# A change to a kernel

A Trainium2 kernel in raw Bass. Each change is traced through the code before it is run; then its result is given, and at the end why.

## The inputs

From the reference program:

~~~python
kernel_name = 'mk_conv_attn_hybrid_d2_conv_nhwc256_r2_70dcaf'
~~~

The reference program's inputs, by name, type and shape:

~~~text
x: float32 [32, 32, 32, 128]
L0_conv_Wq: float32 [128, 128]
L0_conv_bq: float32 [128]
L0_conv_Wk: float32 [128, 128]
L0_conv_bk: float32 [128]
L0_conv_Wv: float32 [128, 128]
L0_conv_bv: float32 [128]
L0_conv_Wo: float32 [128, 128]
L0_conv_bo: float32 [128]
L0_conv_logit_scale: float32 [8, 1, 1]
L0_conv_cpb_w1: float32 [256, 2]
L0_conv_cpb_b1: float32 [256]
L0_conv_cpb_w2: float32 [8, 256]
L1_attn_Wqkv: float32 [128, 384]
L1_attn_Wproj: float32 [128, 128]
L1_attn_bproj: float32 [128]
L1_ffn_gate_w: float32 [128, 8]
L1_ffn_gate_b: float32 [8]
L1_ffn_W1: float32 [8, 128, 256]
L1_ffn_b1: float32 [8, 256]
L1_ffn_W2: float32 [8, 256, 128]
L1_ffn_b2: float32 [8, 128]
~~~

## The kernel

This version passes the check below. Parts that the changes do not touch are left out, as marked.

~~~python
from contextlib import ExitStack
import concourse.bass as bass
import itertools
import numpy as np
from concourse import mybir
P = 128
IMAGES, SIDE, D = 32, 32, 128
TOKENS = SIDE * SIDE
TILES = TOKENS // P
ROWS = P // SIDE
HALF = TOKENS // 2
WS, SHIFT = 8, 4
WTOK = WS * WS
WINDOWS = TOKENS // WTOK
HA, DA = 8, 16
PAIRS = HA // 2
HB, DB = 4, 32
RG = 4
RADIUS = 32
E, HID = 8, 256
CH = HID // P
TOP = 2
# ... lines 23 to 25 left out
PASSES = IMAGES + 3
REL = 2 * WS - 1
GROUPS = (7, 7, 6, 5, 4, 3)
SLOTS = 512
SUB = SLOTS // P
PART = 1
ROOM = PART * SLOTS
KEPT = 16
MOST = max(GROUPS) * TOKENS
REGION = MOST + SLOTS
# ... lines 36 to 60 stand in the diff
F32 = mybir.dt.float32
F32R = mybir.dt.float32r
BF16 = mybir.dt.bfloat16
I32 = mybir.dt.int32
U32 = mybir.dt.uint32
# ... lines 66 to 74 left out
CONST = {}
def _columns():
    at = 0
# ... lines 78 to 90 left out
        a, _ = CONST[name]
# ... lines 92 to 129 left out
    table = tbl[::-1].T.astype(np.float32)
# ... lines 131 to 142 left out
        self.group, self.first = group, first
        self.members = [(m, first + m, k) for m, k in enumerate(tiles)]
        self.end = first + len(tiles)
def plan():
    group_of, last_image = [], []
    for g, size in enumerate(GROUPS):
        group_of += [g] * size
        last_image.append(len(group_of) - 1)
# ... lines 151 to 157 stand in the diff
    last_tile = [max(p.end for p in pairs if p.group == g) for g in range(len(GROUPS))]
    slots, sums, ends, u, s = [], [], {}, 0, 0
    for i in range(PASSES):
        here = [None] * SLOTS_PER_PASS
        for n in range(SLOTS_PER_PASS):
            if u == len(pairs) or i >= PASSES - FREE_PASSES:
                continue
            ready = last_image[pairs[u].group] + 4
            if i > ready or (i == ready and n > 0):
                here[n] = u
                ends[pairs[u].group] = i
# ... lines 169 to 177 stand in the diff
        sums.append(took)
    return group_of, last_image, pairs, last_tile, slots, sums, list(range(u, len(pairs))), s
def hybrid_kernel(nc, x, wq, bq, wk, bk, wv, bv, wo, bo, logit_scale, cpb_w1, cpb_b1, cpb_w2,
# ... lines 181 to 187 stand in the diff
    col_pieces = (((0, SIDE - SHIFT), (SHIFT, SIDE)), ((SIDE - SHIFT, SIDE), (0, SHIFT)))
    IO_DMAS = ROWS * len(col_pieces)
    group_of, last_image, pairs, last_tile, slots, sums, tail, first_tail_sum = plan()
    with ExitStack() as ctx:
        def sb(name, shape, dt=F32):
            return ctx.enter_context(nc.sbuf_tensor(name, shape, dt))
        def bank(name):
            return ctx.enter_context(nc.psum_tensor(name, [P, HALF], F32))
        def sem(name):
            return ctx.enter_context(nc.semaphore(name))
        k = sb("k_consts", [P, CONST_WIDTH])
        def const(name, rows=P):
            a, b = CONST[name]
            return k[0:rows, a:b]
# ... lines 202 to 215 left out
        bias_a = sb("bias_a", [P, 4, HA, WTOK])
# ... lines 217 to 225 left out
        v_a = sb("v_a", [P, WINDOWS, P])
# ... lines 227 to 241 left out
        xn_c = [sb(f"xn_c{n}", [P, TILES, ROW_W]) for n in range(2)]
        xt_c = sb("xt_c", [P, TOKENS])
        lg = sb("lg", [P, TILES, E])
        pr = sb("pr", [P, TILES, E])
        col_c = sb("col_c", [P, 3, TILES])
        cmp_c = [sb(f"cmp_c{n}", [P, TILES, E, E]) for n in range(2)]
        rank_c = sb("rank_c", [P, TILES, E])
        chosen16 = sb("chosen16", [P, TILES + 1, E], BF16)
        cmp_flat = [part[:, :, :, :].rearrange("p t e f -> p (t e f)") for part in cmp_c]
        xn_b = cmp_flat[1].rearrange("p (t d) -> p t d", t=4)
        choice, picked = (cmp_flat[0][:, 128 * n:128 * n + 128].rearrange("p (n t e) -> p n t e", n=TOP, t=TILES)
# ... lines 253 to 259 stand in the diff
        need_tiles = sb("need_tiles", [1, E])
# ... lines 261 to 268 stand in the diff
        wk_b = [sb(f"wk_e{n}", [P, PART, PACK_W])[:, :, :] for n in range(4)]
        xs_b += [flat[:, 0:MOVES * ROW_W].rearrange("p (n j w) -> p n j w", n=PART, j=SUB) for flat in kk_flat]
        wk_b += [flat[:, MOVES * ROW_W:MOVES * ROW_W + PART * PACK_W].rearrange("p (n w) -> p n w", n=PART) for flat in kk_flat]
        xe = sb("xe", [P, 2, ROOM])
# ... lines 273 to 283 stand in the diff
        row_rest = xe[:, 1, 0:2 * P].rearrange("p (n d) -> p n d", n=2)
        cw1_s = yo[0:2, 0, 0:HID // D, :].rearrange("p j d -> p (j d)")
# ... lines 286 to 288 left out
        yg_flat = yg[:, :, :, :].rearrange("p a j d -> p (a j d)")
# ... lines 290 to 295 stand in the diff
        pt_sb = [sb("pt_sb_a", [P, 4, P]), sb("pt_sb_b", [P, 4, P])]
# ... lines 297 to 301 left out
        T, O = bank_to[:, 0, :], bank_to[:, 1, :]
# ... lines 303 to 305 left out
        loaded, table_loaded = sem("loaded"), sem("table_loaded")
# ... lines 307 to 313 stand in the diff
        xr_in = [sem("xr_in_0"), sem("xr_in_1")]
        gn = sem("gn")
        xt_a_ready = sem("xt_a_ready")
        qk_ready, qk_sb, sq_ready, ss_ready, ln_ready, rn_ready, qn_ready, av_ready, av_sb = (
            sem(n) for n in ("qk_ready", "qk_sb", "sq_ready", "ss_ready", "ln_ready", "rn_ready", "qn_ready",
                             "av_ready", "av_sb"))
        outa_ready, outb_ready = sem("outa_ready"), sem("outb_ready")
        ln_b, ln_c = sem("ln_b"), sem("ln_c")
        xt_b_ready, xt_c_ready = sem("xt_b_ready"), sem("xt_c_ready")
        bq_ready, bk_ready, bv_ready, bq_sb, bk_sb, bv_sb = (
            sem(n) for n in ("bq_ready", "bk_ready", "bv_ready", "bq_sb", "bk_sb", "bv_sb"))
        gate = sem("gate")
        two = ("a", "b")
        s_ready, s_added, s_max, s_sub, p_ready, pt_ready, pt_copied, o_ready, o_norm = (
            [sem(f"{n}_{w}") for w in two] for n in ("s_ready", "s_added", "s_max", "s_sub", "p_ready", "pt_ready",
                                                     "pt_copied", "o_ready", "o_norm"))
# ... lines 330 to 343 stand in the diff
                eng.wait_ge(s, v)
        def need_half(eng, s, image, h, per, kth):
            if image >= IMAGES:
                eng.wait_ge(s, 2 * IMAGES * per)
            elif image >= 0 and (2 * image + 1 - h) * per + kth > 0:
                eng.wait_ge(s, (2 * image + 1 - h) * per + kth)
# ... lines 350 to 352 left out
        def after(eng, s, v):
            if v > 0:
                eng.wait_ge(s, v)
        def on(image):
            return 0 <= image < IMAGES
# ... lines 358 to 371 left out
        TAIL_FIRST = pairs[tail[0]].first if tail else pairs[-1].end
        def buffer_of(q):
            if q < TAIL_FIRST:
                return q % 4, q // 4 + 1
            r = q - TAIL_FIRST
            b = 4 + r % 6 if r % 6 < 2 else (TAIL_FIRST + r % 6 - 2) % 4
            before = (TAIL_FIRST + 3 - b) // 4 if b < 4 else 0
            return b, before + r // 6 + 1
        tail_sums, late_sums, at = [[] for _ in tail], [], -1
# ... lines 381 to 399 stand in the diff
        loads = [(wq_s[:], wq), (wk_s[:], wk), (wv_s[:], wv), (wo_s[:], wo),
                 (wqkv_s[:], w_qkv), (wp_s[:], w_proj), (gw_s[:], gate_w),
                 (cols[:, 0:1], bq), (cols[:, 1:2], bk), (cols[:, 2:3], bv), (cols[:, 3:4], logit_scale),
                 (row_b, b_proj.to_broadcast([P, P])), (bo_s, bo.to_broadcast([P, P])),
                 (gb_s[:], gate_b.to_broadcast([P, E]))]
        RELS, UNFOLDED, BIASED, SPLIT = 7, 8, 9, 17
        def load_pair(eng, u):
            pair = pairs[u]
            side, tiles = pair.group % XSIDES, table[pair.group % TABLES]
            if u == 0 or pairs[u - 1].group != pair.group:
# ... lines 410 to 413 left out
                for e in range(E):
                    row = eng.value_load(tiles[0:1, 2 * MAX_TILES + e:2 * MAX_TILES + e + 1],
                                        min_val=0, max_val=BUFFER - SLOTS)
                    rows = x_sorted[side].ap()[bass.ds(row, SLOTS), :].rearrange("(p j) d -> p (j d)", p=P)
                    here = spare[SLOTS * e:SLOTS * e + SLOTS, :].rearrange("(p j) d -> p (j d)", p=P)
                    eng.dma_start(rows, here).then_inc(zeroed, 16)
                eng.wait_ge(zeroed, 16 * (SPARE_DMAS + E * (pair.group + 1)))
            for m, q, kth in pair.members:
# ... lines 422 to 425 left out
                for h in range(PART):
                    at = kth + h
                    row = eng.value_load(tiles[0:1, at:at + 1], min_val=0, max_val=BUFFER - SLOTS)
                    expert = eng.value_load(tiles[0:1, MAX_TILES + at:MAX_TILES + at + 1], min_val=0, max_val=E - 1)
                    rows = x_sorted[side].ap()[bass.ds(row, SLOTS), :].rearrange("(p j) d -> p (j d)", p=P)
# ... lines 431 to 434 left out
        def _(sp):
            for dst, src in table_loads:
                sp.dma_start(dst, src).then_inc(table_loaded, 16)
            def load_image(f):
                for r in range(ROWS):
                    for (p0, p1), (c0, c1) in col_pieces:
                        sp.dma_start(xin[SIDE * r + p0:SIDE * r + p1, :, :], x_rolled[f, r, c0:c1, :, :]).then_inc(x_in, 16)
            def load_residual(a, h):
                need_half(sp, ln_b, a - 1, h, LN_STEPS, 1)
                tiles = slice(4 * h, 4 * h + 4)
                for r in range(ROWS):
# ... lines 446 to 481 stand in the diff
            sp.wait_ge(setup, RELS)
            sp.dma_start(scratch.ap(), rel_s).then_inc(bias_io, 16)
# ... lines 484 to 499 stand in the diff
                    need(sp, xt_a_ready, f, 1, 1)
                    load_image(f + 1)
                if on(c):
# ... lines 503 to 514 stand in the diff
                if on(c):
                    spill(c, 0)
                if first:
                    store_image(first[0])
                if len(first) > 1:
                    bring_back(first[1])
            for s in sums[PASSES - 1][1:]:
                store_image(s)
            for u in tail[0:2]:
# ... lines 524 to 531 stand in the diff
                    bring_back(c)
                while at <= last_image[g]:
# ... lines 534 to 540 stand in the diff
            pe.wait_ge(table_loaded, 16 * len(table_loads))
# ... lines 542 to 849 left out
        def _(act):
# ... lines 851 to 920 left out
            def inverse_sums(n, nb):
                lo, hi = (0 if tiled(n) else P), (2 * P if tiled(nb) else P)
# ... lines 923 to 928 left out
                func(sum_inv[:, lo:hi], O[:, 2 * P + lo:2 * P + hi], ACT.Ln).then_inc(sum_logs, 1)
                act.wait_ge(sum_logs, n + 1)
                func(sum_inv[:, lo:hi], sum_inv[:, lo:hi], ACT.Exp, scale=-1.0).then_inc(inverted, 1)
            def slots_copy(pair, banks):
                size = len(pair.members)
# ... lines 934 to 941 stand in the diff
                w = wk_b[buffer_of(q)[0]]
                after(act, y_done, first)
# ... lines 944 to 952 left out
            def step(i, t):
# ... lines 954 to 1042 left out
            for n in range(-1, len(tail)):
                if n >= 0:
                    pair = pairs[tail[n]]
                    for m, q, _ in pair.members:
                        gelu(q, m, pair.first, tail_banks[n % 4])
                if n + 1 < len(tail):
                    slots_copy(pairs[tail[n + 1]], tail_banks[(n + 1) % 4])
                if n >= 0 and n + 2 < len(tail):
                    load_pair(act, tail[n + 2])
# ... lines 1052 to 1057 stand in the diff
                s, m = s_sb[w], mx_s[w]
                shape = [P, (HA, HB)[w], (WTOK, P)[w]]
                pool.tensor_tensor(s[:, :, :], s[:, :, :], m[:, :, None].to_broadcast(shape), ALU.subtract).then_inc(s_sub[w], 1)
# ... lines 1061 to 1099 stand in the diff
                if tiled(n):
                    below_max(0, n)
                if tiled(nb):
                    below_max(1, nb)
                moves(1)
                moves(2)
                steps_done(pool, o_ready[1], nb)
                moves(3)
            for i in range(-1, PASSES):
                if i == IMAGES:
# ... lines 1110 to 1118 stand in the diff
        @block.vector
        def _(dve):
            tt, ts, stt = dve.tensor_tensor, dve.tensor_scalar, dve.scalar_tensor_tensor
            dve.wait_ge(table_loaded, 16 * len(table_loads))
            dve.wait_ge(setup, 1)
            for c in range(CH):
                ts(hid_s[:, c, :], bank_m[:, c, 0:REL * REL], cb1_s[:, c:c + 1], 0.0, ALU.add, ALU.max).then_inc(setup, 1)
# ... lines 1126 to 1186 left out
            def layer_norm_apply(s, n, h, tok, mv, rs, xn):
# ... lines 1188 to 1190 left out
                for t in range(4):
                    ts(xn[:, t, 0:D], tok[:, 4 * h + t, :], rs[:, 1, t:t + 1], rs[:, 2, t:t + 1], ALU.mult, ALU.add).then_inc(s, 1)
            def window_residual(a, h):
                dve.wait_ge(xr_in[h], 16 * IO_DMAS * (a + 1))
                residual(ln_b, a, h, S[0] if h == 0 else S[3], x_res, t1[a % 2], outa_ready)
            def banded_residual(c, h):
                after(dve, t2_out[h], 16 * c)
                residual(ln_c, c, h, S[1], t1[c % 2], t2, outb_ready)
            def tokens_out(c, h):
                if c >= 2:
                    dve.wait_ge(scattered[h], 16 * TILES * (c - 1))
                layer_norm_apply(ln_c, c, h, t2, mv_c, rs_c, xn_c[c % 2][:, 4 * h:4 * h + 4, :])
            def banded_tokens(b, h):
                need_half(dve, xt_b_ready, b, h, 1, 1)
                need_half(dve, bv_ready, b - 1, h, 1, 1)
                dve.tensor_copy(xt_b[:, HALF * h:HALF * h + HALF], S[0] if h else S[2]).then_inc(ln_b, 1)
            def group_norm_stats(f):
                need(dve, gn, f, GN_STEPS, 1)
# ... lines 1209 to 1252 left out
                def step(n):
                    need(dve, gate, d, GATE_STEPS, n)
# ... lines 1255 to 1262 left out
                def step(n):
                    need(dve, gate, d, GATE_STEPS, n)
# ... lines 1265 to 1270 left out
            def gate_ranks(d):
                def step(n):
                    need(dve, gate, d, GATE_STEPS, n)
# ... lines 1274 to 1283 left out
            def gate_places(d):
# ... lines 1285 to 1288 left out
                    start = place[(d - 1) % 2][:, TILES, None, :]
                need(dve, gate, d, GATE_STEPS, 15)
# ... lines 1291 to 1322 stand in the diff
                here = table[g % TABLES]
# ... lines 1324 to 1330 stand in the diff
                tt(over[:, :, :], const("thresholds", 1)[:, None, :].to_broadcast([1, E, THRESHOLDS]),
                   seen[:, :, None].to_broadcast([1, E, THRESHOLDS]), ALU.is_lt).then_inc(tabled, 1)
                step(3)
                dve.tensor_reduce(need_tiles[:, :], over[:, :, :], AX_X, ALU.add).then_inc(tabled, 1)
                step(4)
                tt(below[:, :, :], need_tiles[:, None, :].to_broadcast([1, E, E]),
                   const("upto", 1).rearrange("p (e f) -> p e f", e=E), ALU.mult).then_inc(tabled, 1)
# ... lines 1338 to 1341 left out
                tt(past[:, :, :], upto[:, None, :].to_broadcast(shape), const("tile_index", 1)[:, :, None].to_broadcast(shape),
                   ALU.is_le).then_inc(tabled, 1)
                step(7)
                tt(past_tiles[:, :, :], past[:, :, :], need_tiles[:, None, :].to_broadcast(shape), ALU.mult).then_inc(tabled, 1)
                dve.tensor_reduce(of_expert[:, :], past[:, :, :], AX_X, ALU.add).then_inc(tabled, 1)
                step(8)
                dve.tensor_reduce(skipped[:, :], past_tiles[:, :, :], AX_X, ALU.add).then_inc(tabled, 1)
# ... lines 1349 to 1380 stand in the diff
                if w == 0:
                    ta = tile_of(n)[1]
                    kind = 2 * (ta // 6) + ta % 2
                    tt(s_sb[0][:, :, :].rearrange("p (r h) n -> p r (h n)", h=2), scores,
                       bias_a[:, kind, :, :].rearrange("p (r h) n -> p r (h n)", h=2), ALU.add).then_inc(s_added[0], 1)
# ... lines 1386 to 1405 left out
            def step(i, t):
# ... lines 1407 to 1427 left out
                if back is not None:
# ... lines 1429 to 1436 stand in the diff
                        unit_vectors(a, 1)
# ... lines 1438 to 1468 left out
                        group_norm_apply(f)
                if t == 4:
# ... lines 1471 to 1477 stand in the diff
                    if on(b):
# ... lines 1479 to 1484 stand in the diff
                    if on(f):
                        unit_vectors(f, 2)
# ... lines 1487 to 1490 left out
                        unit_vectors(f, 0)
# ... lines 1492 to 1499 stand in the diff
                        window_residual(a, 1)
                    if on(f):
                        unit_vectors(f, 3)
            for i in range(-1, PASSES):
                for t in range(TILES):
                    step(i, t)
                    if i == -1 and t == 5:
# ... lines 1507 to 1513 stand in the diff
                for m, q, _ in pairs[u].members:
# ... lines 1515 to 1521 left out
def kernel(x, L0_conv_Wq, L0_conv_bq, L0_conv_Wk, L0_conv_bk, L0_conv_Wv, L0_conv_bv, L0_conv_Wo, L0_conv_bo,
# ... lines 1523 to 1526 left out
    col, row = (lambda v: np.asarray(v).reshape(-1, 1)), (lambda v: np.asarray(v).reshape(1, -1))
# ... lines 1528 to 1548 left out
~~~

## The check

Each version is built for the chip and then run in the instruction-level simulator with its race detector on. The run must end, and the outputs must be finite and agree with the reference within bounds. A version can fail by a data race, a semaphore race, a deadlock, NaN or inf, wrong values, a read of memory that it has not written, or a refusal by the build. The simulator fills memory that was never written with NaN and refuses most reads of bytes that still belong to an earlier tile.

## Change 1, to the kernel above

~~~diff
--- before.py
+++ after.py
@@ -36,25 +36,26 @@
 SPARE = E * SLOTS
 BUFFER = E * REGION + SPARE
 THRESHOLDS = MOST // SLOTS
-SURPLUS = E - 1
-MAX_TILES = TOP * MOST // SLOTS + SURPLUS
+MAX_TILES = TOP * MOST // SLOTS + E - 1
 XSIDES = 3
 FREE_PASSES = 1
+YSIDES = 3
+LATE = 3
+IDS, YO = 8, 3
 TABLES = 3
 SPARE_DMAS = XSIDES
-HOME, ROW_W = D, D + 1
-YO, MOVES = 3, PART * SUB
-IDS = 8
-BACK_AT = (((4, 1), (4, 2), (4, 3), (4, 3), (5, 0), (5, 1), (5, 2), (5, 3)),
-           ((6, 1), (6, 2), (6, 3), (7, 1), (7, 2), (7, 3), (8, 0), (8, 1)),
-           ((9, 1), (9, 2), (10, 0), (10, 1), (10, 2), (11, 0), (11, 1), (11, 2)))
-OUT_AT = ((5, 0), (5, 3), (6, 0), (6, 0), (6, 3), (7, 0), (7, 0), (7, 3), (8, 0), (8, 2), (8, 2), (8, 3),
-          (9, 0), (9, 0), (9, 3), (10, 0))
-OUT_ROWS = (4, 5, 6, 7, 0, 1, 2, 3)
+FILLS = BUFFER // TOKENS
+FILLS_PER_PASS = 12
 SLOTS_PER_PASS = 3
 SUMS_PER_PASS = 2
-TWO_SUMS_FROM = 24
+TWO_SUMS = range(24, 30)
 PAIRS_TO_SUM = 3
+HOME, ROW_W = D, D + 1
+MOVES = PART * SUB
+BACK_AT = (((4, 1), (4, 1), (4, 1), (4, 2), (5, 1), (5, 2), (6, 1), (6, 1)),
+           ((6, 2), (7, 1), (7, 1), (7, 2), (8, 1), (8, 1), (8, 2), (9, 1)),
+           ((9, 1), (9, 2), (10, 1), (10, 1), (10, 2), (11, 1), (11, 1), (11, 2)))
+OUT_ROWS = (4, 5, 6, 7, 0, 1, 2, 3)
 B1_AT = 2 * HID
 B2_AT = B1_AT + CH
 PACK_W = B2_AT + D
@@ -151,7 +152,7 @@
     pairs = []
     at = 0
     for g, size in enumerate(GROUPS):
-        tiles = list(range(0, TOP * size * TOKENS // SLOTS + SURPLUS, PART))
+        tiles = list(range(0, TOP * size * TOKENS // SLOTS + E - 1, PART))
         for k in range(0, len(tiles), 2):
             pairs.append(ExpertPair(g, tiles[k:k + 2], at))
             at = pairs[-1].end
@@ -169,9 +170,9 @@
                 u += 1
         slots.append(here)
         took = []
-        while i < PASSES - FREE_PASSES and len(took) < (SUMS_PER_PASS if i >= TWO_SUMS_FROM else 1) and s < IMAGES:
+        while i < PASSES - FREE_PASSES and len(took) < (SUMS_PER_PASS if i in TWO_SUMS else 1) and s < IMAGES:
             g = group_of[s]
-            if u < len(pairs) and pairs[u].group <= g or ends.get(g, PASSES) >= i:
+            if g >= LATE or u < len(pairs) and pairs[u].group <= g or ends.get(g, PASSES) >= i:
                 break
             took.append(s)
             s += 1
@@ -181,7 +182,9 @@
                   w_qkv, w_proj, b_proj, gate_w, gate_b, w_experts, consts, early, rel_table, unfold, spare, out):
     scratch = nc.dram_tensor("rel_bias_scratch", [HA, REL * REL], F32)
     x_sorted = [nc.dram_tensor(f"x_sorted_{n}", [BUFFER, ROW_W], F32) for n in range(XSIDES)]
-    y_tokens = [nc.dram_tensor(f"y_tokens_{g}", [TOP * (size * TOKENS + SPARE), D], F32) for g, size in enumerate(GROUPS)]
+    y_sorted = [nc.dram_tensor(f"y_sorted_{n}", [BUFFER, D], F32) for n in range(YSIDES)]
+    y_tokens = {g: nc.dram_tensor(f"y_tokens_{g}", [TOP * (GROUPS[g] * TOKENS + SPARE), D], F32)
+                for g in range(LATE, len(GROUPS))}
     t2_kept = nc.dram_tensor("t2_kept", [IMAGES, P, TILES * D], F32)
     x_rolled = x.rearrange("a (t r) c d -> a r c t d", r=ROWS)
     out_rolled = out.rearrange("a (t r) c d -> a r c t d", r=ROWS)
@@ -253,7 +256,7 @@
                           for n in range(2))
         place = [sb(f"place{n}", [P, TILES + 1, E]) for n in range(2)]
         place_f = sb("place_f", [P, TOP * TILES])
-        place_i = sb("place_i", [P, 2, TOP * TILES], U32)
+        place_i = sb("place_i", [P, KEPT, TOP * TILES], U32)
         weight = sb("weight", [P, KEPT, TOP * TILES])
         seen = sb("seen", [1, E])
         over = cmp_flat[0][0:1, 0:E * THRESHOLDS].rearrange("p (e n) -> p e n", e=E)
@@ -261,8 +264,8 @@
         below = cmp_flat[0][0:1, E * THRESHOLDS:E * (THRESHOLDS + E)].rearrange("p (e f) -> p e f", e=E)
         upto = sb("upto", [1, E])
         past_tiles, past = (flat[0:1, 0:MAX_TILES * E].rearrange("p (k e) -> p k e", e=E) for flat in cmp_flat)
-        of_expert, skipped, in_region = (here[0:1, :, :].rearrange("p t e -> p (t e)")[:, 0:MAX_TILES]
-                                         for here in (lg, pr, rank_c))
+        of_expert, skipped, in_region, from_row = (
+            cmp_flat[1][0:1, MAX_TILES * (E + n):MAX_TILES * (E + n + 1)] for n in range(4))
         table = [sb(f"table{n}", [1, 2 * MAX_TILES + E], I32) for n in range(TABLES)]
         kk_flat = [kk[:, :, :, :].rearrange("p h a n -> p (h a n)") for kk in kk_a]
         xs_b = [sb(f"xs{n}", [P, PART, SUB, ROW_W])[:, :, :, :] for n in range(4)]
@@ -273,11 +276,10 @@
         hid = sb("hid", [P, 4, ROOM])
         yo = sb("yo", [P, YO, MOVES, D])
         back_to = sb("back_to", [P, IDS, MOVES], U32)
-        yg = sb("yg", [P, 2, TILES * TOP, D])
+        yg = sb("yg", [P, 2, TOP * TILES, D])
         t2_back = sb("t2_back", [P, TILES, D])
-        y_home = [yg[:, n, :, :].rearrange("p (t n) d -> p t n d", n=TOP) for n in range(2)]
-        y_home += [flat.rearrange("p (t n d) -> p t n d", n=TOP, d=D) for flat in (
-            bias_a[:, :, :, :].rearrange("p k h n -> p (k h n)"), v_a[:, :, :].rearrange("p w d -> p (w d)"))]
+        y_room = [yg[:, n, :, :].rearrange("p j d -> p (j d)") for n in range(2)] + [
+            bias_a[:, :, :, :].rearrange("p k h n -> p (k h n)"), v_a[:, :, :].rearrange("p w d -> p (w d)")]
         t2_home = [t2_back[:, :, :]] + [flat.rearrange("p (t d) -> p t d", d=D) for flat in (
             xraw[:, :], xn_a[:, :], sq_a[:, 0:2, :].rearrange("p a n -> p (a n)"))]
         row_a, row_b, bo_s = (xe[:, 0, P * n:P * n + P] for n in range(3))
@@ -290,6 +292,7 @@
         unf_s = yg_flat[0:WS, 0:HA * REL * WS].rearrange("p (y w) -> p y w", w=WS)
         fold_s = yg_flat[0:WS, 1024:1024 + WS * P]
         early_s = yg_flat[:, 2048:2048 + EARLY_WIDTH]
+        zero = t2_back[:, :, :].rearrange("p t d -> p (t d)")
         s_sb = [sb("s_sb_a", [P, HA, WTOK]), sb("s_sb_b", [P, HB, P])]
         mx_s = [sb("mx_a", [P, HA]), sb("mx_b", [P, HB])]
         p_sb = [sb("p_sb_a", [P, 4, P]), sb("p_sb_b", [P, 4, P])]
@@ -307,7 +310,8 @@
         setup = sem("setup")
         scale_capped, rows_split = sem("scale_capped"), sem("rows_split")
         setup_act = sem("setup_act")
-        zeroed = sem("zeroed")
+        blank, zeroed = sem("blank"), sem("zeroed")
+        filled = [sem(f"filled_{n}") for n in range(YSIDES)]
         bias_io = sem("bias_io")
         ready = sem("ready")
         x_in = sem("x_in")
@@ -330,14 +334,15 @@
         sum_logs, inverted = sem("sum_logs"), sem("inverted")
         t2_out, t2_in = [sem("t2_out_0"), sem("t2_out_1")], [sem(f"t2_in_{n}") for n in range(4)]
         scattered, tabled = [sem("scattered_0"), sem("scattered_1")], sem("tabled")
-        second, ids_kept = sem("second"), sem("ids_kept")
+        homes_set, ids_kept = sem("homes_set"), sem("ids_kept")
         tile_in = [sem(f"tile_in_{n}") for n in range(6)]
         tile_t, xe_ready, z_ready, gelu_ready, y_done, yo_ready = (
             sem(n) for n in ("tile_t", "xe_ready", "z_ready", "gelu_ready", "y_done", "yo_ready"))
         y_out = [sem(f"y_out_{n}") for n in range(YO)]
         y_in = [sem(f"y_in_{n}") for n in range(4)]
+        gathered = [sem("gathered_0"), sem("gathered_1")]
         summed, stored = sem("summed"), [sem(f"stored_{n}") for n in range(4)]
-        LN_STEPS, GN_STEPS, GATE_STEPS, TABLE_STEPS, SUM_STEPS = 17, 17, 24, 14, 3
+        LN_STEPS, GN_STEPS, GATE_STEPS, TABLE_STEPS, SUM_STEPS = 17, 17, 23, 14, 3
         def need(eng, s, image, per, kth):
             v = count(image, per, kth)
             if v is not None:
@@ -381,19 +386,29 @@
         for c in range(first_tail_sum, IMAGES):
             at = max([at + 1] + [n + PAIRS_TO_SUM for n, u in enumerate(tail) if pairs[u].group == group_of[c]])
             (tail_sums[at] if at < len(tail) else late_sums).append(c)
-        def home_of(c):
+        first_late = last_image[LATE - 1] + 1
+        late_tile = last_tile[LATE - 1]
+        def room_of(c):
             if c < first_tail_sum:
                 return c % 2, 0
             r = (c - first_tail_sum) % 4
             return (2, 3, first_tail_sum % 2, (first_tail_sum + 1) % 2)[r], (1, 2, 3, 0)[r]
-        homes = [home_of(c) for c in range(IMAGES)]
+        rooms = [room_of(c) for c in range(IMAGES)]
         def y_uses(c):
-            return sum(homes[n][0] == homes[c][0] for n in range(c))
+            return sum(rooms[n][0] == rooms[c][0] for n in range(c))
+        def loads_before(c):
+            return sum(rooms[n][0] == rooms[c][0] for n in range(first_late, c))
         def t2_uses(c):
-            return sum(homes[n][1] == homes[c][1] for n in range(c))
+            return sum(rooms[n][1] == rooms[c][1] for n in range(c))
+        def by_choice(c):
+            flat = y_room[rooms[c][0]]
+            return flat.rearrange("p (n t d) -> p n t d", n=TOP, d=D) if c < first_late else flat.rearrange(
+                "p (t n d) -> p n t d", n=TOP, d=D)
+        def landed(k, done):
+            return sum(16 if q < late_tile else 16 * MOVES for q in range(k, done, YO))
         def tiles_landed(eng, done):
             for k in range(YO):
-                after(eng, y_out[k], 16 * MOVES * ((done + YO - 1 - k) // YO))
+                after(eng, y_out[k], landed(k, done))
         block = ctx.enter_context(nc.Block())
         table_loads = [(tab_s, rel_table), (cw1_s, cpb_w1), (cb1_s[:], cpb_b1),
                        (cw2_s[:], cpb_w2.rearrange("(c p) n -> p c n", p=P)), (fold_s, unfold), (early_s, early), (k[:], consts)]
@@ -446,36 +461,60 @@
                     for (p0, p1), (c0, c1) in col_pieces:
                         sp.dma_start(x_res[SIDE * r + p0:SIDE * r + p1, tiles, :],
                                      x_rolled[a, r, c0:c1, tiles, :]).then_inc(xr_in[h], 16)
+            def store_pair(u):
+                pair = pairs[u]
+                if pair.group >= LATE:
+                    return
+                side, tiles = pair.group % YSIDES, table[pair.group % TABLES]
+                if pair.group >= YSIDES:
+                    sp.wait_ge(summed, SUM_STEPS * (last_image[pair.group - YSIDES] + 1))
+                else:
+                    sp.wait_ge(filled[side], 16 * FILLS)
+                for m, q, kth in pair.members:
+                    sp.wait_ge(yo_ready, q + 1)
+                    for h in range(PART):
+                        row = sp.value_load(tiles[0:1, kth + h:kth + h + 1], min_val=0, max_val=BUFFER - SLOTS)
+                        rows = y_sorted[side].ap()[bass.ds(row, SLOTS), :].rearrange("(p j) d -> p (j d)", p=P)
+                        sp.dma_start(rows, yo[:, q % YO, SUB * h:SUB * h + SUB, :].rearrange("p j d -> p (j d)")
+                                     ).then_inc(y_out[q % YO], 16)
             def spill(c, h):
                 need_half(sp, ln_c, c, h, LN_STEPS, 1)
                 sp.dma_start(t2_kept.ap()[c, :, HALF * h:HALF * h + HALF],
                              t2[:, 4 * h:4 * h + 4, :].rearrange("p t d -> p (t d)")).then_inc(t2_out[h], 16)
             def bring_back(c):
-                home, kept = homes[c]
+                room, kept = rooms[c]
+                if c == 0:
+                    sp.wait_ge(zeroed, 16 * SPARE_DMAS)
+                    for side in range(YSIDES):
+                        sp.wait_ge(filled[side], 16 * FILLS)
                 if c == first_tail_sum:
                     sp.wait_ge(s_added[0], IMAGES * TILES)
                     sp.wait_ge(o_ready[0], IMAGES * TILES)
                     sp.wait_ge(qn_ready, 4 * IMAGES)
                     sp.wait_ge(av_ready, 3 * IMAGES)
                 if t2_uses(c):
-                    sp.wait_ge(summed, SUM_STEPS * (max(n for n in range(c) if homes[n][1] == kept) + 1))
+                    sp.wait_ge(summed, SUM_STEPS * (max(n for n in range(c) if rooms[n][1] == kept) + 1))
                 for h in range(2):
                     sp.wait_ge(t2_out[h], 16 * (c + 1))
                 sp.dma_start(t2_home[kept].rearrange("p t d -> p (t d)"), t2_kept.ap()[c, :, :]).then_inc(t2_in[kept], 16)
-                after(sp, stored[home], 16 * IO_DMAS * y_uses(c))
-                tiles_landed(sp, last_tile[group_of[c]])
-                first = last_image[group_of[c] - 1] + 1 if group_of[c] else 0
-                at = TOP * (SPARE + TOKENS * (c - first))
-                rows = y_tokens[group_of[c]].ap()[at:at + TOP * TOKENS, :]
-                sp.dma_start(y_home[home].rearrange("p t n d -> p (t n d)"),
-                             rows.rearrange("(p r) d -> p (r d)", p=P)).then_inc(y_in[home], 16)
+                if c >= first_late:
+                    g = group_of[c]
+                    after(sp, stored[room], 16 * IO_DMAS * y_uses(c))
+                    tiles_landed(sp, last_tile[g])
+                    at = TOP * (SPARE + TOKENS * (c - last_image[g - 1] - 1))
+                    rows = y_tokens[g].ap()[at:at + TOP * TOKENS, :]
+                    sp.dma_start(y_room[room], rows.rearrange("(p r) d -> p (r d)", p=P)).then_inc(y_in[room], 16)
             def store_image(c):
                 sp.wait_ge(summed, SUM_STEPS * (c + 1))
-                home = homes[c][0]
+                room = rooms[c][0]
                 for r in range(ROWS):
                     for (p0, p1), (c0, c1) in col_pieces:
                         sp.dma_start(out_rolled[c, r, c0:c1, :, :],
-                                     y_home[home][SIDE * r + p0:SIDE * r + p1, :, 0, :]).then_inc(stored[home], 16)
+                                     by_choice(c)[SIDE * r + p0:SIDE * r + p1, 0, :, :]).then_inc(stored[room], 16)
+            def fill(n):
+                side, part = n // FILLS, n % FILLS
+                rows = y_sorted[side].ap()[TOKENS * part:TOKENS * (part + 1), :].rearrange("(p j) d -> p (j d)", p=P)
+                sp.dma_start(rows, zero).then_inc(filled[side], 16)
             load_image(0)
             for dst, src in loads:
                 sp.dma_start(dst, src).then_inc(loaded, 16)
@@ -484,16 +523,19 @@
             sp.wait_ge(bias_io, 16)
             unfolded = bass.AP(scratch, 0, [[1, WS], [REL, HA * REL], [1, WS]])
             sp.dma_start(unf_s, unfolded).then_inc(bias_io, 16)
+            sp.wait_ge(blank, 1)
             for side in range(XSIDES):
                 sp.dma_start(x_sorted[side].ap()[E * REGION:BUFFER, :].rearrange("(p j) d -> p (j d)", p=P),
                              spare[SPARE:2 * SPARE, :].rearrange("(p j) d -> p (j d)", p=P)).then_inc(zeroed, 16)
             for i in range(-1, PASSES):
                 a, b, c, f = i, i - 1, i - 2, i + 1
-                here = slots[i] if i >= 0 else [None] * 3
+                before, here = slots[i - 1] if i > 0 else [None] * 3, slots[i] if i >= 0 else [None] * 3
                 first = sums[i] if i >= 0 else []
                 late = sums[i - 1][1:] if i > 0 else []
                 if on(a):
                     load_residual(a, 1)
+                if before[2] is not None:
+                    store_pair(before[2])
                 if here[1] is not None:
                     load_pair(sp, here[1])
                 if on(f + 1):
@@ -503,12 +545,19 @@
                     spill(c, 1)
                 for s in late:
                     store_image(s)
+                if here[0] is not None:
+                    store_pair(here[0])
                 if first:
                     bring_back(first[0])
                 if here[2] is not None:
                     load_pair(sp, here[2])
                 if on(a):
                     load_residual(a, 0)
+                if here[1] is not None:
+                    store_pair(here[1])
+                if i >= 0:
+                    for n in range(FILLS_PER_PASS * i, min(FILLS_PER_PASS * (i + 1), YSIDES * FILLS)):
+                        fill(n)
                 following = slots[i + 1][0] if i + 1 < PASSES else None
                 if following is not None:
                     load_pair(sp, following)
@@ -524,8 +573,7 @@
                 load_pair(sp, u)
             at = first_tail_sum
             for g in range(group_of[first_tail_sum], len(GROUPS)):
-                here = range(max(first_tail_sum, last_image[g - 1] + 1), last_image[g] + 1)
-                for c in here:
+                for c in range(max(first_tail_sum, last_image[g - 1] + 1), last_image[g] + 1):
                     if c - 4 >= at:
                         store_image(at)
                         at += 1
@@ -534,7 +582,7 @@
                     store_image(at)
                     at += 1
             for n in range(4):
-                sp.wait_ge(stored[n], 16 * IO_DMAS * sum(home == n for home, _ in homes))
+                sp.wait_ge(stored[n], 16 * IO_DMAS * sum(room == n for room, _ in rooms))
         @block.tensor
         def _(pe):
             mm, tr = pe.matmul, pe.transpose
@@ -934,8 +982,8 @@
                 act.wait_ge(tile_t, pair.end)
                 after(act, z_ready, CH * pair.first)
                 func(flat(xe[:, 0:size, :]), flat(banks[:, 0:size, :]), ACT.Copy).then_inc(xe_ready, size)
-                for _, q, _ in pair.members:
-                    after(act, y_out[(q - IDS) % YO], 16 * MOVES * ((q - IDS) // YO + 1))
+                for _, q, _ in pair.members if pair.group >= LATE else ():
+                    after(act, y_out[(q - IDS) % YO], landed((q - IDS) % YO, q - IDS + 1))
                     func(back_to[:, q % IDS, :].rearrange("p (n j) -> p n j", n=PART), xs_b[buffer_of(q)[0]][:, :, :, HOME],
                          ACT.Copy).then_inc(ids_kept, 1)
             def gelu(q, m, first, banks):
@@ -1052,6 +1100,7 @@
         @block.gpsimd
         def _(pool):
             pool.memset(v_a[:, :, :], 0.0).then_inc(setup_act, 1)
+            pool.memset(zero, 0.0).then_inc(blank, 1)
             pool.wait_ge(ready, 3)
             def below_max(w, n):
                 pool.wait_ge(s_max[w], n + 1)
@@ -1061,39 +1110,60 @@
             def scatter(d, n):
                 t, choice = OUT_ROWS[n % TILES], n // TILES
                 pool.wait_ge(gate, GATE_STEPS * (d + 1))
-                if choice:
-                    pool.wait_ge(second, 2 * d + (1 if t >= 4 else 2))
+                if d >= first_late:
+                    pool.wait_ge(homes_set, 3 * (d - first_late) + (1 if not choice else 2 if t >= 4 else 3))
                 if group_of[d] >= XSIDES:
                     pool.wait_ge(tile_t, last_tile[group_of[d] - XSIDES])
                 pool.indirect_dma_start(out=x_sorted[group_of[d] % XSIDES].ap(),
                                         out_offset=bass.IndirectOffsetOnAxis(
-                                            ap=place_i[:, d % 2, TILES * choice + t:TILES * choice + t + 1], axis=0),
+                                            ap=place_i[:, d % KEPT, TILES * choice + t:TILES * choice + t + 1], axis=0),
                                         in_=xn_c[d % 2][:, t, :], in_offset=None).then_inc(scattered[t // 4], 16)
             def scatter_back(u, k):
                 _, q, _ = pairs[u].members[k // MOVES]
                 if k % MOVES == 0:
-                    pool.wait_ge(ids_kept, q + 1)
+                    pool.wait_ge(ids_kept, q - late_tile + 1)
                     pool.wait_ge(yo_ready, q + 1)
                 j = k % MOVES
                 pool.indirect_dma_start(out=y_tokens[pairs[u].group].ap(),
                                         out_offset=bass.IndirectOffsetOnAxis(ap=back_to[:, q % IDS, j:j + 1], axis=0),
                                         in_=yo[:, q % YO, j, :], in_offset=None).then_inc(y_out[q % YO], 16)
+            def gather(c, n):
+                done, side = last_tile[group_of[c]], group_of[c] % YSIDES
+                if n == 0:
+                    tiles_landed(pool, done)
+                    after(pool, stored[c % 2], 16 * IO_DMAS * (c // 2))
+                pool.indirect_dma_start(out=yg[:, c % 2, n, :], out_offset=None, in_=y_sorted[side].ap(),
+                                        in_offset=bass.IndirectOffsetOnAxis(ap=place_i[:, c % KEPT, n:n + 1], axis=0)
+                                        ).then_inc(gathered[c % 2], 16)
             def step(i, t):
                 d = i - 3
                 n, nb = TILES * i + t, TILES * i + t - LAG
+                now, before = sums[i] if i >= 0 else [], sums[i - 1] if i > 0 else []
+                def share(lo, hi, k):
+                    return range(lo + (hi - lo) * k // 4, lo + (hi - lo) * (k + 1) // 4)
                 def moves(k):
                     for j in (i - 1, i):
-                        at = (t + TILES * (i - j), k)
                         for slot in range(SLOTS_PER_PASS):
                             u = slots[j][slot] if 0 <= j < PASSES else None
-                            if u is not None:
+                            if u is not None and pairs[u].group >= LATE:
                                 for m, when in enumerate(BACK_AT[slot][0:MOVES * len(pairs[u].members)]):
-                                    if when == at:
+                                    if when == (t + TILES * (i - j), k):
                                         scatter_back(u, m)
-                        if on(j - 3):
-                            for row, when in enumerate(OUT_AT):
-                                if when == at:
-                                    scatter(j - 3, row)
+                    if t >= 5 and on(d):
+                        scatter(d, 4 * (t - 5) + k)
+                    if t == 0 and on(d - 1):
+                        scatter(d - 1, 12 + k)
+                    first = (0, 4, 8, 12, 16) if len(now) == 1 else (0, 6, 12, 16, 16)
+                    if now and 1 <= t <= 4:
+                        for row in share(first[t - 1], first[t], k):
+                            gather(now[0], row)
+                    first = (0, 6, 8, 10, 12)
+                    if len(now) > 1 and t >= 4:
+                        for row in share(first[t - 4], first[t - 3], k):
+                            gather(now[1], row)
+                    if len(before) > 1 and t == 0:
+                        for row in share(12, TOP * TILES, k):
+                            gather(before[1], row)
                 if tiled(n):
                     pool.wait_ge(s_ready[0], n + 1)
                 moves(0)
@@ -1110,9 +1180,8 @@
                     pool.wait_ge(xt_a_ready, IMAGES)
                 for t in range(TILES):
                     step(i, t)
-            for row, (t, _) in enumerate(OUT_AT):
-                if t >= TILES:
-                    scatter(IMAGES - 1, row)
+            for k in range(12, TOP * TILES):
+                scatter(IMAGES - 1, k)
             for u in tail:
                 for k in range(MOVES * len(pairs[u].members)):
                     scatter_back(u, k)
@@ -1291,32 +1360,31 @@
                 tt(place[d % 2][:, :, :], O[:, 0:(TILES + 1) * E].rearrange("p (t e) -> p t e", e=E),
                    start.to_broadcast([P, TILES + 1, E]), ALU.add).then_inc(gate, 1)
             def homes_of(d, choice, tiles):
-                first = last_image[group_of[d] - 1] + 1 if group_of[d] else 0
-                return ts(xn_c[d % 2][:, tiles, HOME], const("home")[:, tiles], float(TOP * TOKENS * (d - first) + choice),
-                          None, ALU.add)
+                first = last_image[group_of[d] - 1] + 1
+                ts(xn_c[d % 2][:, tiles, HOME], const("home")[:, tiles], float(TOP * TOKENS * (d - first) + choice),
+                   None, ALU.add).then_inc(homes_set, 1)
+            def second_homes(d, h):
+                dve.wait_ge(scattered[h], 16 * (TILES * d + 4))
+                homes_of(d, 1, slice(4 * h, 4 * h + 4))
             def gate_choices(d):
                 def step(n):
                     need(dve, gate, d, GATE_STEPS, n)
                 for n in range(TOP):
                     ts(choice[:, n, :, :], rank_c[:, :, :], float(n), None, ALU.is_equal).then_inc(gate, 1)
-                homes_of(d, 0, slice(0, TILES)).then_inc(gate, 1)
                 step(18)
                 tt(picked[:, :, :, :], choice[:, :, :, :], pr[:, None, :, :].to_broadcast([P, TOP, TILES, E]),
                    ALU.mult).then_inc(gate, 1)
-                step(20)
+                step(19)
                 dve.tensor_reduce(weight[:, d % KEPT, :].rearrange("p (n t) -> p n t", n=TOP), picked[:, :, :, :], AX_X,
                                   ALU.add).then_inc(gate, 1)
-                step(21)
+                step(20)
                 tt(picked[:, :, :, :], choice[:, :, :, :], place[d % 2][:, None, 0:TILES, :].to_broadcast([P, TOP, TILES, E]),
                    ALU.mult).then_inc(gate, 1)
-                step(22)
+                step(21)
                 dve.tensor_reduce(place_f[:, :].rearrange("p (n t) -> p n t", n=TOP), picked[:, :, :, :], AX_X,
                                   ALU.add).then_inc(gate, 1)
-                step(23)
-                dve.tensor_copy(place_i[:, d % 2, :], place_f[:, :]).then_inc(gate, 1)
-            def second_homes(d, h):
-                dve.wait_ge(scattered[h], 16 * (TILES * d + 4))
-                homes_of(d, 1, slice(4 * h, 4 * h + 4)).then_inc(second, 1)
+                step(22)
+                dve.tensor_copy(place_i[:, d % KEPT, :], place_f[:, :]).then_inc(gate, 1)
             def tile_table(g, c):
                 def step(n):
                     dve.wait_ge(tabled, TABLE_STEPS * g + n)
@@ -1324,7 +1392,7 @@
                 total = place[c % 2][0:1, TILES, :]
                 need(dve, gate, c, GATE_STEPS, 16)
                 if g >= TABLES:
-                    dve.wait_ge(yo_ready, last_tile[g - TABLES])
+                    tiles_landed(dve, last_tile[g - TABLES])
                 tt(seen[:, :], total, const("base", 1), ALU.subtract).then_inc(tabled, 1)
                 dve.tensor_copy(here[:, 2 * MAX_TILES:], total).then_inc(tabled, 1)
                 step(2)
@@ -1349,32 +1417,33 @@
                 step(9)
                 stt(in_region[:, :], of_expert[:, :], float(REGION), const("tile_rows", 1), ALU.mult, ALU.add).then_inc(tabled, 1)
                 step(11)
-                stt(in_region[:, :], skipped[:, :], -float(SLOTS), in_region[:, :], ALU.mult, ALU.add).then_inc(tabled, 1)
+                stt(from_row[:, :], skipped[:, :], -float(SLOTS), in_region[:, :], ALU.mult, ALU.add).then_inc(tabled, 1)
                 step(12)
-                dve.tensor_copy(here[:, 0:MAX_TILES], in_region[:, :]).then_inc(tabled, 1)
+                dve.tensor_copy(here[:, 0:MAX_TILES], from_row[:, :]).then_inc(tabled, 1)
                 ts(here[:, MAX_TILES:2 * MAX_TILES], of_expert[:, :], float(E - 1), None, ALU.min).then_inc(tabled, 1)
             def slots_back(q, m, banks):
-                buffer = buffer_of(q)[0]
-                w = wk_b[buffer]
+                w = wk_b[buffer_of(q)[0]]
                 dve.wait_ge(y_done, q + 1)
-                after(dve, y_out[q % YO], 16 * MOVES * (q // YO))
+                after(dve, y_out[q % YO], landed(q % YO, q))
                 tt(yo[:, q % YO, :, :].rearrange("p (n j) d -> p n j d", n=PART),
                    banks[:, m, :].rearrange("p (n j d) -> p n j d", n=PART, j=SUB),
                    w[:, :, None, B2_AT:B2_AT + D].to_broadcast([P, PART, SUB, D]), ALU.add).then_inc(yo_ready, 1)
             def sum_experts(c, steps):
-                home, kept = homes[c]
-                rows = y_home[home]
+                room, kept = rooms[c]
+                rows = by_choice(c)
                 if 0 in steps:
-                    dve.wait_ge(y_in[home], 16 * (y_uses(c) + 1))
-                    tt(rows.rearrange("p t n d -> p n t d"), rows.rearrange("p t n d -> p n t d"),
-                       weight[:, c % KEPT, :].rearrange("p (n t) -> p n t", n=TOP)[:, :, :, None].to_broadcast(
-                           [P, TOP, TILES, D]), ALU.mult).then_inc(summed, 1)
+                    if c < first_late:
+                        dve.wait_ge(gathered[room], 16 * TOP * TILES * (c // 2 + 1))
+                    else:
+                        dve.wait_ge(y_in[room], 16 * (loads_before(c) + 1))
+                    tt(rows, rows, weight[:, c % KEPT, :].rearrange("p (n t) -> p n t", n=TOP)[:, :, :, None].to_broadcast(
+                        [P, TOP, TILES, D]), ALU.mult).then_inc(summed, 1)
                 if 1 in steps:
                     dve.wait_ge(summed, SUM_STEPS * c + 1)
-                    tt(rows[:, :, 0, :], rows[:, :, 0, :], rows[:, :, 1, :], ALU.add).then_inc(summed, 1)
+                    tt(rows[:, 0, :, :], rows[:, 0, :, :], rows[:, 1, :, :], ALU.add).then_inc(summed, 1)
                     dve.wait_ge(summed, SUM_STEPS * c + 2)
                     dve.wait_ge(t2_in[kept], 16 * (t2_uses(c) + 1))
-                    tt(rows[:, :, 0, :], rows[:, :, 0, :], t2_home[kept], ALU.add).then_inc(summed, 1)
+                    tt(rows[:, 0, :, :], rows[:, 0, :, :], t2_home[kept], ALU.add).then_inc(summed, 1)
             def biased(w, n):
                 steps_done(dve, p_ready[w], n)
                 scores = bank_s[:, :, P * w:P * w + P]
@@ -1429,8 +1498,6 @@
                     for m, q, _ in back.members:
                         slots_back(q, m, bank_m)
                 if t == 0:
-                    if on(d - 1):
-                        second_homes(d - 1, 0)
                     if on(b):
                         layer_norm_stats(ln_b, b, 1, t1[b % 2], st_b, mv_b)
                     if on(a):
@@ -1471,7 +1538,11 @@
                     if on(b):
                         layer_norm_stats(ln_b, b, 0, t1[b % 2], st_b, mv_b)
                     if on(d):
+                        if d < min(2, first_late):
+                            dve.memset(xn_c[d][:, :, HOME], 0.0)
                         gate_choices(d)
+                        if d >= first_late:
+                            homes_of(d, 0, slice(0, TILES))
                         if last_image[group_of[d]] == d:
                             tile_table(group_of[d], d)
                 if t == 5:
@@ -1479,6 +1550,8 @@
                         layer_norm_apply(ln_b, b, 0, t1[b % 2], mv_b, rs_b, xn_b)
                     if now:
                         sum_experts(now[0], (0,))
+                if t >= 6 and on(d) and d >= first_late:
+                    second_homes(d, 7 - t)
                 if t == 6:
                     if on(b):
                         banded_tokens(b, 0)
@@ -1492,8 +1565,6 @@
                     if now:
                         sum_experts(now[0], (1, 2))
                 if t == 7:
-                    if on(d):
-                        second_homes(d, 1)
                     if on(c):
                         tokens_out(c, 0)
                     if on(a):
@@ -1507,7 +1578,6 @@
                         output_rows()
                 if i == -1:
                     window_bias()
-            second_homes(IMAGES - 1, 0)
             for s in sums[PASSES - 1][1:]:
                 sum_experts(s, (0, 1, 2))
             for n, u in enumerate(tail):
~~~

### Trace

1. Hunks in order.
- Constants: YSIDES=3, LATE=3, FILLS, FILLS_PER_PASS=12, TWO_SUMS=range(24,30), new BACK_AT; OUT_AT is gone.
- `plan`: late groups take no sum inside the passes.
- DRAM: three `y_sorted`; `y_tokens` only for groups 3 to 5.
- SBUF: `place_i` grows to KEPT entries; `of_expert`, `skipped`, `in_region`, `from_row` move into `cmp_flat[1]`; `zero` aliases `t2_back`; `y_room` replaces `y_home`.
- Semaphores: `blank`, `filled`, `gathered`, `homes_set`; GATE_STEPS 24 to 23.
- SP: `store_pair`, `fill`, new `bring_back`. ACT: `back_to` only for late groups.
- Pool: memset of `zero`, `gather`, new scatter times.
- DVE: HOME memset, `homes_of`, `second_homes`, `tile_table` wait and scratch, `sum_experts`.

2. Plan by hand. Last images are 6, 13, 19, 24, 28, 31. Group 0 has 28+7=35 tiles, 18 pairs, ready=10: pass 10 takes 2, passes 11-15 take 15, pass 16 takes 1, so ends[0]=16. Group 1 runs 17 to 23. Group 2 has 31 tiles, 16 pairs: 2 in pass 23, 12 in 24-27, 2 in 28. Sums: images 0-6 in passes 17-23; (7,8), (9,10), (11,12), 13 in 24-27; none in 28; (14,15) in 29; 16-19 in 30-33. first_tail_sum=20 and first_late=20, so `gather` never meets a tail image and the tail rooms never meet an early one.

3. Are `y_sorted` rows written before `gather` reads them? BUFFER = 8*7680+4096 = 65536, FILLS=64, 192 fills at 12 per pass fill passes 0-15. Each fill covers 1024x128 elements from `zero` [128,1024], which matches. `zero` is memset by Pool with `blank`, which SP awaits. Group 0 stores await `filled[0] >= 1024`. `gather` awaits `y_out` of stores issued after that wait, so the fills come before it. `bring_back(0)` overwrites `t2_back` only after all three `filled` reach 1024. Closed.

4. Do stores land where the gather looks? The load and the store both use `(p j) d` from the same table row; the gather uses the `place_i` row with which the token was scattered. Spare tiles start at E*REGION=61440 and up to 7 fit in 8 slots. `yg` index n is choice*8+t, matching `p (n t d)` for c<20 and `weight`. Late images use `(t n d)` with the old home numbering. Store and sum go through `by_choice`, so the values agree.

5. Is `place_i[c % 16]` still alive at the gather? c=0 gathers in pass 17 while d=14; d=16 writes slot 0 in pass 19, after DVE awaited `gathered`. c=7 in pass 24 has d=21, overwritten in pass 26. c=15 gathers in pass 29, overwritten by d=31 in pass 34. Closed.

6. Gate counts: choices end at 18, then tt 19, reduce 20, tt 21, reduce 22, copy 23. Each `step` names the preceding count, and the total is GATE_STEPS=23. `tile_table` needs 16, which `gate_places` still supplies.

7. Can `y_out` be met by other increments? SP adds 16 per early tile, Pool 64 per late one; `landed` sums `range(k, done, 3)` accordingly. Tile q+3 is not written to `yo` until DVE sees `landed(q%3, q+3)`, so its DMA follows full arrival of q. The Trainium skill warns that two in-flight DMAs on one semaphore can fill each other's count; this chain keeps them apart. `ids_kept` starts at late_tile for both the increment and `q - late_tile + 1`.

8. `gathered`: 256 per image; image c+2 gathers only after `stored[c%2]`, itself after `summed`. The DVE wait 256*(c//2+1) is exact. Pass 25: c=9 waits for store 7 (end of pass 24), c=10 at t=4 waits for store 8, which SP issues as `late` in pass 25. Could that cycle? It needs the DVE sum of image 8 and `spill(c, 1)` before Pool's t=4. The last gathers of image 8 are at t=0; the DVE lines for the second sum and the PE lines are left out, so no cycle can be shown.

9. HOME column. `homes_set` per late image: 1 (all tiles), 2 (h=1 at t=6), 3 (h=0 at t=7). Scatter n=0-3 (tiles 4-7) are at t=5, 4-7 at t=6, 8-11 at t=7 needing 2, 12-15 at the next t=0 needing 3. `second_homes(d,1)` waits `scattered[1] >= 16*(8d+4)`, supplied at t=5; h=0 is supplied at t=6. Second choices cannot be issued before their homes, so the count is unambiguous. The leftover scatters of image 31 use 12..15. For d=20, `tokens_out` already awaited images through 18.

10. Early HOME: d=0 and 1 are memset in `xn_c[0]`, `xn_c[1]`, and `layer_norm_apply` writes only 0:D. The memset carries no increment. Is the scatter ordered behind it? Scatter waits `gate` 23*(d+1), raised by later DVE instructions after several own-semaphore waits. The Trainium skill calls the Vector queue strict FIFO and says the next op does not start until the pipe empties, so the last increment follows the memset.

11. `tile_table` scratch: 35*8=280, then four rows of 35 to 420, within 512; `past` occupies 0-279. `over` and `below` lie in `cmp_flat[0]`. `xn_b` aliases `cmp_flat[1]` and is written at t=5 by the same engine, after the reads at t=4. The compare arrays had already replaced its older contents. The `tiles_landed` wait for g=3,4,5 in passes 27, 31, 34 concerns groups finished in 16, 23, 28.

12. SP order: `store_pair(before[2])` awaits a pair whose buffers `load_pair(here[1])` needs anyway; slot 0 is stored before `load_pair(here[2])`, slot 1 before `following`. Ring of three: slot 1's second tile needs slot 0's first store, issued mid-pass; slot 2's second tile needs slot 1's first store; the next slot 0 needs `before[2]`, early in the next pass. No cycle appears in the printed lines.

13. Tail: room 0 has 10 earlier uses, so `stored` waits count 10 images, whereas `y_in` uses `loads_before`, which is 0 for c=22. Both match. Space grows by 14*16*4=896 bytes.

14. No printed line yields a fault. The riskiest new access is the gather into `yg` from `y_sorted`; `tiles_landed`, with `stored` and `gathered` around it, closes it. What remains is the t=4 wait for `stored` in two-sum passes, a possible hang hidden in omitted lines. The forecast is a pass.

Verdict before the run: it passes the check (chance of passing: 74 in 100).

### Result

The version failed with a semaphore race.

~~~text
SemaphoreRace: DVE (I-47092) waits for semaphore $166 scattered_0 >= 128, which can be met by Pool (I-40190) (incremented it to 80), Pool (I-40198) (incremented it to 96), Pool (I-40202) (incremented it to 112), Pool (I-40207) (incremented it to 128) and also by Pool (I-40258) (incremented it to 144), Pool (I-40266) (incremented it to 160), Pool (I-40270) (incremented it to 176), Pool (I-40275) (incremented it to 192): on hardware the wait may pass after either.
~~~

## Trying a fix

The wait `scattered_0 >= 128` is `tokens_out(2, 0)` at t=7 of pass 4, before `xn_c[0]` is rewritten. Each image gives a half eight increments of 16. Those to 80, 96, 112 and 128 are image 0's second choices for tiles 0-3, issued at t=0 of pass 4 by `scatter(d - 1, 12 + k)`. Those to 144 through 192 are image 1's first choices, issued at t=6 by `scatter(d, 4 * (t - 5) + k)`. They wait only for `gate`, raised at t=4, so they follow neither the DVE wait nor image 0's completions, and can fill its count. The change takes the `second_homes` waits away from images below `first_late`, and this set it off: in the old schedule `second_homes(d, 1)` waited on `scattered[1]` at t=7, right before `tokens_out(c, 0)`. A repair must put one image's increments behind the previous image's full count. `scatter` does that for both halves and the leftover calls.

~~~diff
--- before.py
+++ after.py
@@ -1111,4 +1111,6 @@
                 t, choice = OUT_ROWS[n % TILES], n // TILES
                 pool.wait_ge(gate, GATE_STEPS * (d + 1))
+                if n in (0, 4):
+                    after(pool, scattered[t // 4], 16 * TILES * d)
                 if d >= first_late:
                     pool.wait_ge(homes_set, 3 * (d - first_late) + (1 if not choice else 2 if t >= 4 else 3))
~~~

At n=0 Pool has issued exactly 128*d on `scattered[1]`, and at n=4 exactly 128*d on `scattered[0]`, so both new waits are exact and need only DMAs already issued. Every increment of image d then follows all that `tokens_out` counts. No deadlock arises, since those scatters await nothing further, and no space is added. `second_homes` stays closed by `homes_set`. The remaining risk is a later fault the first one hid, such as the `zeroed` wait in `bring_back` or a two-sum pass. Chance of passing: 70 in 100.

The patched version stopped with an error in the simulator.

~~~text
RuntimeError: Attempt to update semaphore #185 y_out_2 in software dma but it must start at 0 and instead its value is 528
~~~

### A second try, on top of the first

The race on `scattered_0` no longer shows, and a second fault that it hid does. The simulator requires a semaphore updated by a software DMA to be 0 at its first such use; the Trainium skill's DMA page says the same. The change shares `y_out` between two issuers: `store_pair` raises it by 16 per early tile from SP, `scatter_back` from Pool, by software, per late move. Groups 0 to 2 hold 35 + 35 + 31 = 101 tiles; `range(2, 101, 3)` has 33 members, and 33 * 16 = 528, the value on `y_out_2`. `y_out_0` and `y_out_1` would hold 544 each. SP's stores need semaphores of their own, and every wait built on `landed` must split its count: `tiles_landed`, `slots_back` and the ACT wait before `back_to`.

~~~diff
--- before.py
+++ after.py
@@ -340,4 +340,5 @@
             sem(n) for n in ("tile_t", "xe_ready", "z_ready", "gelu_ready", "y_done", "yo_ready"))
         y_out = [sem(f"y_out_{n}") for n in range(YO)]
+        y_kept = [sem(f"y_kept_{n}") for n in range(YO)]
         y_in = [sem(f"y_in_{n}") for n in range(4)]
         gathered = [sem("gathered_0"), sem("gathered_1")]
@@ -405,9 +406,10 @@
             return flat.rearrange("p (n t d) -> p n t d", n=TOP, d=D) if c < first_late else flat.rearrange(
                 "p (t n d) -> p n t d", n=TOP, d=D)
-        def landed(k, done):
-            return sum(16 if q < late_tile else 16 * MOVES for q in range(k, done, YO))
+        def landed(eng, k, done):
+            after(eng, y_kept[k], 16 * sum(q < late_tile for q in range(k, done, YO)))
+            after(eng, y_out[k], 16 * MOVES * sum(q >= late_tile for q in range(k, done, YO)))
         def tiles_landed(eng, done):
             for k in range(YO):
-                after(eng, y_out[k], landed(k, done))
+                landed(eng, k, done)
         block = ctx.enter_context(nc.Block())
         table_loads = [(tab_s, rel_table), (cw1_s, cpb_w1), (cb1_s[:], cpb_b1),
@@ -477,5 +479,5 @@
                         rows = y_sorted[side].ap()[bass.ds(row, SLOTS), :].rearrange("(p j) d -> p (j d)", p=P)
                         sp.dma_start(rows, yo[:, q % YO, SUB * h:SUB * h + SUB, :].rearrange("p j d -> p (j d)")
-                                     ).then_inc(y_out[q % YO], 16)
+                                     ).then_inc(y_kept[q % YO], 16)
             def spill(c, h):
                 need_half(sp, ln_c, c, h, LN_STEPS, 1)
@@ -984,5 +986,5 @@
                 func(flat(xe[:, 0:size, :]), flat(banks[:, 0:size, :]), ACT.Copy).then_inc(xe_ready, size)
                 for _, q, _ in pair.members if pair.group >= LATE else ():
-                    after(act, y_out[(q - IDS) % YO], landed((q - IDS) % YO, q - IDS + 1))
+                    landed(act, (q - IDS) % YO, q - IDS + 1)
                     func(back_to[:, q % IDS, :].rearrange("p (n j) -> p n j", n=PART), xs_b[buffer_of(q)[0]][:, :, :, HOME],
                          ACT.Copy).then_inc(ids_kept, 1)
@@ -1427,5 +1429,5 @@
                 w = wk_b[buffer_of(q)[0]]
                 dve.wait_ge(y_done, q + 1)
-                after(dve, y_out[q % YO], landed(q % YO, q))
+                landed(dve, q % YO, q)
                 tt(yo[:, q % YO, :, :].rearrange("p (n j) d -> p n j d", n=PART),
                    banks[:, m, :].rearrange("p (n j d) -> p n j d", n=PART, j=SUB),
~~~

`y_out` now rises only from Pool's software DMAs and starts at 0; `y_kept` rises only from SP. Each split wait asks for the same tiles as before, and tile q+3 still follows tile q's arrival through `slots_back`, so uncounted increments stay ordered. `gathered` and `scattered` have Pool as their only issuer. Three more semaphores, after number 185, should fit in 256. The run had reached the first late tile, so the tail and the late sums remain untested. Chance of passing: 80 in 100.

The patched version passed the check.

The pass confirms both repairs: no race on the `scattered` waits, and Pool's first update of `y_out` finds it at 0; no chip ran it. The two patches together cure both faults. The first try said that a repair must put one image's increments behind the previous image's full count; that is too strict, since increments ordered after the DVE wait would be safe as well. The first patch gives up the overlap of image d's first scatters in a half with image d-1's last ones there. No run tested the wait at n=0 alone; the message named only `scattered_0`.

## Why change 1 failed

The rule for the race, from the message and the warning that step 7 cites: an increment that a wait does not count is harmless if it comes after the wait or after the increments that the wait counts; here image 1's came after neither. The old code issued these scatters later, at `(6, 3), (7, 0), (7, 0), (7, 3)`, and had `second_homes` wait for every image; the later times give no order against the t=7 wait, so it was the `second_homes` wait before it that satisfied the checker. A chip run would be exposed too: DVE could overwrite tiles 0 to 3 of `xn_c[0]` while a scatter may still read them.

The rule for the second fault, from the second run: a semaphore that software DMAs raise must be at 0 at the first of them, so it cannot still hold the counts of another issuer then. Before the change `scatter_back` on Pool was the one issuer on `y_out`.

The trace in hindsight. No step checked the wait in `tokens_out` against the new scatter times. Step 9 recounted `homes_set` and `second_homes`, then used `tokens_out` as a closing line without asking which increments could meet its own count. It looked at late images only, although the change also takes the `second_homes` waits away from images 0 to 19. Writing out pass 4 for both engines would have shown the race.

Step 7 raised this very hazard and applied it to `y_out` alone, where its chain holds. It also wrote down that SP and Pool both raise `y_out`, but asked only whether the counts add up and stay in order, not whether a software DMA may start on a semaphore that already holds a count.

Step 10 gave too strong a reason. The drain of the Vector pipe spaces the starts of instructions and is no fence for the data they write, so it does not by itself order the memset before a later increment. The passing run reported no fault there.

Step 14 was false in saying that no printed line yields a fault: both faults stand in printed lines. It named `yg` as riskiest and the t=4 `stored` wait as the remaining hang; the patched version keeps both and passed.

To carry over. When a change moves DMA issues or drops intermediate waits on a semaphore, recheck every remaining wait on it: list the increments that may already be in flight at that wait and ask whether the next image's can supply the count. When it adds an issuer, list the issuers of each semaphore and give software DMAs one that is still 0 at their first use.
